# A change to a kernel

A Trainium2 kernel in Tile for eight cores. Each change is traced through the code before it is run; then its result is given, and at the end why.

## The inputs

From the reference program:

~~~python
kernel_name = 'mk_prb_d1_jaxref_r8_9a3f7e'
_drawn_inputs = setup_float32
def setup_float32(seed: int=0):
    np.random.seed(seed)
    _w = jnp.asarray
    def _L0_attn_setup():
        import jax, jax.numpy as jnp
        import numpy as np
        B, S, E, H = (4, 256, 128, 16)
        D = E // H
        def _split_heads(x):
            b, s, _ = x.shape
            return x.reshape(b, s, H, D).transpose(0, 2, 1, 3)
        key = jax.random.key(0)
        ks = jax.random.split(key, 6)
        scale = 1.0 / np.sqrt(E)
        return {'inputs': jax.random.normal(ks[0], (B, S, E), dtype=jnp.float32), 'Wq': jax.random.normal(ks[1], (E, E), dtype=jnp.float32) * scale, 'bq': jnp.zeros((E,), dtype=jnp.float32), 'Wk': jax.random.normal(ks[2], (E, E), dtype=jnp.float32) * scale, 'bk': jnp.zeros((E,), dtype=jnp.float32), 'Wv': jax.random.normal(ks[3], (E, E), dtype=jnp.float32) * scale, 'bv': jnp.zeros((E,), dtype=jnp.float32), 'Wo': jax.random.normal(ks[4], (E, E), dtype=jnp.float32) * scale, 'bo': jnp.zeros((E,), dtype=jnp.float32)}
    _L0_attn_in = _L0_attn_setup()
    def _L0_ffn_setup():
        import jax, jax.numpy as jnp
        import numpy as np
        TOP_K = 2
        key = jax.random.key(0)
        k0, k1, k2, k3, k4 = jax.random.split(key, 5)
        B, S, D, H, E = (4, 256, 128, 256, 8)
        x = jax.random.normal(k0, (B, S, D), dtype=jnp.float32)
        router_w = jax.random.normal(k1, (E, D), dtype=jnp.float32) * D ** (-0.5)
        w_gate = jax.random.normal(k2, (E, D, H), dtype=jnp.float32) * D ** (-0.5)
        w_up = jax.random.normal(k3, (E, D, H), dtype=jnp.float32) * D ** (-0.5)
        w_down = jax.random.normal(k4, (E, H, D), dtype=jnp.float32) * H ** (-0.5)
        return {'x': x, 'router_w': router_w, 'w_gate': w_gate, 'w_up': w_up, 'w_down': w_down}
    _L0_ffn_in = _L0_ffn_setup()
    _d = {'L0_attn_inputs': _L0_attn_in['inputs'], 'L0_attn_Wq': _L0_attn_in['Wq'], 'L0_attn_bq': _L0_attn_in['bq'], 'L0_attn_Wk': _L0_attn_in['Wk'], 'L0_attn_bk': _L0_attn_in['bk'], 'L0_attn_Wv': _L0_attn_in['Wv'], 'L0_attn_bv': _L0_attn_in['bv'], 'L0_attn_Wo': _L0_attn_in['Wo'], 'L0_attn_bo': _L0_attn_in['bo'], 'L0_ffn_router_w': _L0_ffn_in['router_w'], 'L0_ffn_w_gate': _L0_ffn_in['w_gate'], 'L0_ffn_w_up': _L0_ffn_in['w_up'], 'L0_ffn_w_down': _L0_ffn_in['w_down']}
    _x0 = _d['L0_attn_inputs']
    _d['L0_attn_inputs'] = jax.random.normal(jax.random.fold_in(jax.random.key(0), 1), (4, 1024, 128), dtype=_x0.dtype)
    del _x0
    return _d
def setup_float32(seed=0):
    import zlib
    import numpy as np
    out = dict(_drawn_inputs(seed))
    spreads = {'L0_attn_bq': (0.0, 0.8),
     'L0_attn_bk': (0.0, 0.8),
     'L0_attn_bv': (0.0, 0.1),
     'L0_attn_bo': (0.0, 0.1)}
    factors = {}
    for name, (base, spread) in spreads.items():
        noise = np.random.default_rng([zlib.crc32(name.encode()), seed]).standard_normal(out[name].shape)
        drawn = base * np.exp(spread * noise) if base else spread * noise
        out[name] = jnp.asarray(drawn.astype(out[name].dtype))
    for name, factor in factors.items():
        out[name] = (out[name] * factor).astype(out[name].dtype)
    return out
def setup_inputs():
    return {k: jnp.asarray(v).astype(jnp.bfloat16) for k, v in setup_float32(0).items()}
~~~

## The kernel

This version passes the check below.

~~~python
import concourse.bass as bass
from concourse import mybir
from concourse.libnrt import (
    PhysicalAddress,
    get_dma_mask_from_physical,
    logical_to_physical_core_id,
)
F32 = mybir.dt.float32
BF16 = mybir.dt.bfloat16
I32 = mybir.dt.int32
ALU = mybir.AluOpType
ACT = mybir.ActivationFunctionType
AX = mybir.AxisListType
SAFE_SCORE = 70.0
def input_shard_spec():
    return {"L0_attn_inputs": (("core_a", "core_b"), None, None)}
def _constants(nc, cp):
    ident = cp.tile([128, 128], BF16, name="ident")
    nc.gpsimd.memset(ident[:], 1.0)
    nc.gpsimd.affine_select(
        out=ident[:], in_=ident[:], compare_op=ALU.is_equal, fill=0.0,
        base=0, pattern=[[-1, 128]], channel_multiplier=1,
    )
    scr = cp.tile([128, 2], F32, name="scr")
    nc.gpsimd.memset(scr[:], 1e-5)
    vext = cp.tile([128, 8, 16, 9], BF16, name="vext")
    nc.gpsimd.memset(vext[:], 1.0)
    recv = cp.tile([128, 8, 512], BF16, name="recv")
    nc.gpsimd.memset(recv[:], 0.0)
    return ident, scr, vext, recv
def kernel(tc, ins, outs):
    nc = tc.nc
    out = outs[0]
    x_in = ins["L0_attn_inputs"]
    Wq, Wk, Wv, Wo = (ins["L0_attn_" + n] for n in ("Wq", "Wk", "Wv", "Wo"))
    bq, bk, bv, bo = (ins["L0_attn_" + n] for n in ("bq", "bk", "bv", "bo"))
    rw, wg, wu, wd = (ins["L0_ffn_" + n] for n in ("router_w", "w_gate", "w_up", "w_down"))
    PE, DVE, POOL, SP, ACTE = (
        mybir.EngineType.PE,
        mybir.EngineType.DVE,
        mybir.EngineType.Pool,
        mybir.EngineType.SP,
        mybir.EngineType.Activation,
    )
    INV = 1.0 / (8.0**0.5)
    with (
        tc.sbuf_pool(name="const", bufs=1) as cp,
        tc.sbuf_pool(name="pp", bufs=6) as ppool,
        tc.sbuf_pool(name="hp", bufs=3) as hpool,
        tc.psum_pool(name="ps", bufs=3) as ps,
        tc.psum_pool(name="pw", bufs=1) as pw,
        tc.psum_pool(name="po", bufs=1) as po,
        tc.manual_schedule(),
        tc.collective(
            replica_groups=[list(range(8))], shared_outs=[(consts := _constants(nc, cp))[3][:]], sems=3
        ) as cc,
    ):
        ident, scr, vext, recv = consts
        x_sb = cp.tile([128, 2, 4, 128], BF16, name="x_sb")
        nc.sync.dma_start(out=x_sb[:], in_=x_in[0].rearrange("(h p j) d -> p h j d", h=2, p=128, j=4))
        wqk = cp.tile([128, 2, 128], BF16, name="wqk")
        wg_sb = cp.tile([128, 8, 256], BF16, name="wg_sb")
        nc.sync.dma_start(out=wg_sb[:, 0:2], in_=wg[0:2].rearrange("e d h -> d e h"))
        nc.sync.dma_start(out=wqk[:, 1], in_=Wk[:, :])
        nc.sync.dma_start(out=wqk[:, 0], in_=Wq[:, :])
        bqk = cp.tile([128, 2], BF16, name="bqk")
        nc.scalar.dma_start(out=bqk[:, 0:1], in_=bq[:].unsqueeze(1))
        nc.scalar.dma_start(out=bqk[:, 1:2], in_=bk[:].unsqueeze(1))
        nc.sync.dma_start(out=wg_sb[:, 2:8], in_=wg[2:8].rearrange("e d h -> d e h"))
        wvo = cp.tile([128, 2, 128], BF16, name="wvo")
        nc.sync.dma_start(out=wvo[:, 0], in_=Wv[:, :])
        bvo_bc = cp.tile([128, 2, 128], BF16, name="bvo_bc")
        nc.sync.dma_start(out=bvo_bc[:, 0], in_=bv[:].unsqueeze(0).to_broadcast([128, 128]))
        rw_sb = cp.tile([8, 128], BF16, name="rw_sb")
        nc.sync.dma_start(out=rw_sb[:], in_=rw[:, :])
        wu_sb = cp.tile([128, 8, 256], BF16, name="wu_sb")
        nc.sync.dma_start(out=wu_sb[:], in_=wu[:].rearrange("e d h -> d e h"))
        nc.sync.dma_start(out=bvo_bc[:, 1], in_=bo[:].unsqueeze(0).to_broadcast([128, 128]))
        wd_sb = cp.tile([128, 8, 2, 128], BF16, name="wd_sb")
        nc.sync.dma_start(out=wd_sb[:], in_=wd[:].rearrange("e (c p) d -> p e c d", p=128))
        nc.sync.dma_start(out=wvo[:, 1], in_=Wo[:, :])
        ones = cp.tile([128, 512], BF16, name="ones")
        nc.vector.memset(ones[:], 1.0)
        half = nc.partition_id(engines=[DVE, POOL]) % 2
        bcol = cp.tile([128, 2], F32, name="bcol")
        nc.gpsimd.tensor_copy(out=bcol[:], in_=bqk[:])
        nc.scalar.activation(scr[:, 0:1], scr[:, 1:2], ACT.Sqrt)
        idv = ident[:].rearrange("p (g s d) -> p s g d", g=4, s=4)
        km = cp.tile([128, 4], F32, name="km")
        nc.vector.tensor_reduce(out=km[:], in_=idv, axis=AX.XY, op=ALU.add)
        kone = cp.tile([128, 5], F32, name="kone")
        nc.vector.tensor_reduce(out=kone[:, 0:4], in_=idv[:, :, :, 0], axis=AX.X, op=ALU.add)
        nc.vector.tensor_copy(out=kone[:, 4:5], in_=kone[:, 0:1])
        qm = cp.tile([128, 4], F32, name="qm")
        nc.vector.tensor_scalar(
            out=qm[:], in0=kone[:, 1:5], scalar1=-1.0, scalar2=1.0, op0=ALU.mult, op1=ALU.add
        )
        blk = cp.tile([128, 16], F32, name="blk")
        nc.vector.tensor_reduce(
            out=blk[:], in_=ident[:].rearrange("p (h d) -> p h d", d=8), axis=AX.X, op=ALU.add
        )
        warm = ps.tile([128, 2, 512], F32, name="warm", tag="s")
        for i in range(64):
            nc.tensor.matmul(warm[:, i % 2, 0:80], lhsT=ones[:, 0:128], rhs=ones[:, 0:80], start=True, stop=True)
        xs = cp.tile([128, 1, 4, 128], BF16, name="xs")
        stats = cp.tile([128, 2, 4, 6], F32, name="stats")
        mv = cp.tile([128, 2, 4, 2], F32, name="mv")
        rstd = cp.tile([128, 2, 4], F32, name="rstd")
        std = cp.tile([128, 4], F32, name="std")
        nmr = cp.tile([128, 4], F32, name="nmr")
        vare = cp.tile([128, 4], F32, name="vare")
        mhalf = cp.tile([128, 4], F32, name="mhalf")
        nc.vector.memset(mhalf[:], -0.5)
        xn = cp.tile([128, 2, 4, 128], BF16, name="xn")
        xnT = cp.tile([128, 2, 512], BF16, name="xnT")
        xnTm = xnT[:, 0]
        def own(h):
            return x_sb[:, bass.ds(1 - half if h else half, 1)].squeeze(1)
        def ln_apply(h, j):
            nc.vector.tensor_scalar(
                out=xn[:, h, j], in0=own(h)[:, j], scalar1=mv[:, h, j, 0:1], scalar2=rstd[:, h, j : j + 1],
                op0=ALU.subtract, op1=ALU.mult,
            )
        def bn_stats(h, js):
            for j in js:
                nc.vector.bn_stats(out=stats[:, h, j], in_=own(h)[:, j])
        def bn_aggr(h, js):
            for j in js:
                nc.vector.bn_aggr(out=mv[:, h, j], in_=stats[:, h, j])
        qc = cp.tile([128, 512], BF16, name="qc")
        kc = cp.tile([128, 2, 512], BF16, name="kc")
        qT = cp.tile([128, 4, 512], BF16, name="qT")
        kT = cp.tile([128, 4, 2, 512], BF16, name="kT")
        sg = cp.tile([128, 16, 512], BF16, name="sg")
        def xtrans(h, js, pool, tag):
            tp = pool.tile([128, len(js), 128], BF16, name="tp", tag=tag)
            for i, j in enumerate(js):
                nc.tensor.transpose(tp[:, i], xn[:, h, j], ident[:])
            return tp
        def proj(i, h, pool, tag):
            w = pool.tile([128, 512], F32, name="w", tag=tag)
            nc.tensor.matmul(w[:], lhsT=wqk[:, i], rhs=xnT[:, h], start=True, stop=True)
            return w
        def gate_silu(c0):
            gp = ps.tile([128, 2, 512], F32, name="gp", tag="s")
            for c in (c0, c0 + 1):
                nc.tensor.matmul(
                    gp[:, c - c0], lhsT=wg_sb[:, c // 2, (c % 2) * 128 : (c % 2 + 1) * 128], rhs=xnTm,
                    start=True, stop=True,
                )
            nc.scalar.activation(sg[:, c0 : c0 + 2], gp[:], ACT.Silu)
        def kset(s, h):
            nc.gpsimd.tensor_scalar(
                out=kT[:, s, h], in0=kc[:, h], scalar1=km[:, s : s + 1], scalar2=kone[:, s + 1 : s + 2],
                op0=ALU.mult, op1=ALU.add,
            )
        def qset(s):
            nc.gpsimd.tensor_scalar(
                out=qT[:, s], in0=qc[:], scalar1=qm[:, s : s + 1], scalar2=0.0, op0=ALU.mult, op1=ALU.add
            )
        def bias(eng, dst, w, i):
            eng.tensor_scalar(out=dst, in0=w[:], scalar1=1.0, scalar2=bcol[:, i : i + 1], op0=ALU.mult, op1=ALU.add)
        def flat(t):
            return t[:].rearrange("p j t -> p (j t)")
        xmT = cp.tile([128, 4, 128], BF16, name="xmT")
        rwT = cp.tile([128, 8], BF16, name="rwT")
        lgc = cp.tile([128, 5, 8], F32, name="lgc")
        lg = cp.tile([128, 4, 8], F32, name="lg")
        mw = cp.tile([128, 4, 8], F32, name="mw")
        mx8 = cp.tile([128, 4, 8], F32, name="mx8")
        rep = cp.tile([128, 4, 8], F32, name="rep")
        sel = cp.tile([128, 4, 8], F32, name="sel")
        th = cp.tile([128, 4, 8], F32, name="th")
        gs = cp.tile([128, 4], F32, name="gs")
        gate = cp.tile([128, 4, 8], BF16, name="gate")
        am = cp.tile([128, 3], F32, name="am")
        pr = cp.tile([128, 1], F32, name="pr")
        bmax = cp.tile([1, 1], F32, name="bmax")
        okf = cp.tile([1, 1], I32, name="okf")
        def amax(i, src):
            nc.vector.tensor_reduce(
                out=am[:, i : i + 1], in_=src, axis=AX.X, op=ALU.max, apply_absolute_value=True
            )
        def match(j):
            nc.vector.match_replace(out=rep[:, j], in_to_replace=mx8[:, j], in_values=lg[:, j], imm_value=-3.0e38)
        sq = lambda a, b: nc.scalar.activation(std[:, a:b], mv[:, 0, a:b, 1], ACT.Sqrt, bias=scr[:, 1:2])
        bn_stats(0, (0, 1))
        bn_aggr(0, (0, 1))
        sq(0, 2)
        bn_stats(0, (2, 3))
        bn_aggr(0, (2, 3))
        sq(2, 4)
        nc.scalar.activation(scr[:, 0:1], scr[:, 1:2], ACT.Silu)
        nc.vector.reciprocal(rstd[:, 0, 0:2], std[:, 0:2])
        ln_apply(0, 0)
        nc.vector.reciprocal(rstd[:, 0, 2:4], std[:, 2:4])
        for j in (1, 2, 3):
            ln_apply(0, j)
        tps = [xtrans(0, (0, 1), pw, "w"), xtrans(0, (2, 3), po, "o")]
        for i, tp in enumerate(tps):
            nc.vector.tensor_copy(out=xnT[:, 0, 256 * i : 256 * i + 256], in_=flat(tp))
        gate_silu(0)
        ko = proj(1, 0, po, "o")
        bn_stats(1, range(4))
        bn_aggr(1, range(4))
        nc.vector.tensor_scalar_add(vare[:], mv[:, 1, :, 1], 1e-5)
        nc.gpsimd.tensor_tensor(out=rstd[:, 1], in0=vare[:], in1=mhalf[:], op=ALU.pow)
        nc.gpsimd.tensor_tensor(out=nmr[:], in0=mv[:, 1, :, 0], in1=rstd[:, 1], op=ALU.mult)
        nc.gpsimd.tensor_scalar(out=nmr[:], in0=nmr[:], scalar1=-1.0, scalar2=0.0, op0=ALU.mult, op1=ALU.add)
        for j in (2, 3):
            nc.gpsimd.tensor_scalar(
                out=xn[:, 1, j], in0=own(1)[:, j], scalar1=rstd[:, 1, j : j + 1], scalar2=nmr[:, j : j + 1],
                op0=ALU.mult, op1=ALU.add,
            )
        gate_silu(2)
        cq = proj(0, 0, pw, "w")
        nc.vector.tensor_copy(out=xs[:, 0], in_=own(0))
        bias(nc.vector, kc[:, 0], ko, 1)
        bias(nc.vector, qc[:], cq, 0)
        gate_silu(4)
        gate_silu(6)
        for j in (0, 1):
            ln_apply(1, j)
        tr = pw.tile([128, 5, 128], BF16, name="tr", tag="w")
        for j in range(4):
            nc.tensor.transpose(tr[:, j], xs[:, 0, j], ident[:])
        nc.tensor.transpose(tr[:, 4, 0:8], rw_sb[:], ident[0:8, 0:8])
        nc.vector.tensor_copy(out=xmT[:], in_=tr[:, 0:4])
        nc.vector.tensor_copy(out=rwT[:], in_=tr[:, 4, 0:8])
        gate_silu(8)
        tp = xtrans(1, range(4), po, "o")
        gate_silu(10)
        nc.vector.tensor_copy(out=xnT[:, 1], in_=flat(tp))
        ko = proj(1, 1, pw, "w")
        w = po.tile([128, 5, 8], F32, name="w", tag="o")
        for j in range(4):
            nc.tensor.matmul(w[:, j], lhsT=xmT[:, j], rhs=rwT[:], start=True, stop=True)
        nc.tensor.matmul(w[:, 4], lhsT=ones[:, 0:128], rhs=rwT[:], start=True, stop=True)
        amax(0, qc[:])
        amax(1, kc[:, 0])
        bias(nc.vector, kc[:, 1], ko, 1)
        nc.vector.tensor_copy(out=lgc[:], in_=w[:])
        amax(2, kc[:, 1])
        nc.vector.tensor_tensor(
            out=mw[:], in0=mv[:, 0, :, 0].unsqueeze(2).to_broadcast([128, 4, 8]),
            in1=lgc[:, 4].unsqueeze(1).to_broadcast([128, 4, 8]), op=ALU.mult,
        )
        nc.vector.scalar_tensor_tensor(
            out=pr[:], in0=am[:, 1:2], scalar=am[:, 2:3], in1=am[:, 0:1], op0=ALU.max, op1=ALU.mult
        )
        nc.vector.tensor_tensor(out=lg[:], in0=lgc[:, 0:4], in1=mw[:], op=ALU.subtract)
        gate_silu(12)
        gate_silu(14)
        kset(0, 0)
        for s, h in ((0, -1), (1, 0), (1, -1), (0, 1), (1, 1), (2, 0), (2, 1), (2, -1), (3, 0), (3, 1), (3, -1)):
            qset(s) if h < 0 else kset(s, h)
        bd_ps = po.tile([1, 16], F32, name="bd_ps", tag="o")
        nc.tensor.matmul(bd_ps[:], lhsT=pr[:], rhs=blk[:], start=True, stop=True)
        nc.vector.tensor_tensor(
            out=lg[:], in0=lg[:], in1=rstd[:, 0].unsqueeze(2).to_broadcast([128, 4, 8]), op=ALU.mult
        )
        nc.vector.reduce_max(out=bmax[:], in_=bd_ps[:], axis=AX.X)
        nc.vector.tensor_scalar(out=okf[:], in0=bmax[:], scalar1=SAFE_SCORE / INV, scalar2=None, op0=ALU.is_le)
        def vproj(h):
            w = (po if h else pw).tile([128, 512], F32, name="w", tag="o" if h else "w")
            for j in range(4):
                nc.tensor.matmul(
                    w[:, j * 128 : (j + 1) * 128], lhsT=xnT[:, h, j * 128 : (j + 1) * 128], rhs=wvo[:, 0],
                    start=True, stop=True,
                )
            return w
        def vbias(h, w):
            nc.vector.tensor_tensor(
                out=vext[:, 4 * h : 4 * h + 4, :, 0:8],
                in0=w[:].rearrange("p (b h d) -> p b h d", h=16, d=8),
                in1=bvo_bc[:, 0].rearrange("p (h d) -> p h d", d=8).unsqueeze(1).to_broadcast([128, 4, 16, 8]),
                op=ALU.add,
            )
        gT = cp.tile([8, 512], BF16, name="gT")
        gD = nc.dram_tensor("gD", [8, 512], BF16)
        gB = cp.tile([128, 8, 512], BF16, name="gB")
        xge = cp.tile([128, 8, 512], BF16, name="xge")
        xbo = cp.tile([128, 4, 128], F32, name="xbo")
        def gate_bc():
            w = pw.tile([8, 512], F32, name="w", tag="w")
            for j in range(4):
                nc.tensor.matmul(
                    w[:, j * 128 : (j + 1) * 128], lhsT=gate[:, j], rhs=ident[:], start=True, stop=True
                )
            nc.vector.tensor_copy(out=gT[:], in_=w[:])
            nc.sync.dma_start(out=gD[:], in_=gT[:])
            for e in range(0, 8, 4):
                nc.sync.dma_start(
                    out=gB[:, e : e + 4], in_=gD[e : e + 4].unsqueeze(0).to_broadcast([128, 4, 512])
                )
            nc.gpsimd.tensor_tensor(
                out=xbo[:], in0=xs[:, 0], in1=bvo_bc[:, 1].unsqueeze(1).to_broadcast([128, 4, 128]), op=ALU.add
            )
        def scale_x(e):
            nc.vector.tensor_tensor(out=xge[:, e], in0=gB[:, e], in1=xnTm, op=ALU.mult)
        hT = cp.tile([128, 16, 512], BF16, name="hT")
        def up(c):
            w = pw.tile([128, 512], F32, name="w", tag="w")
            nc.tensor.matmul(
                w[:], lhsT=wu_sb[:, c // 2, (c % 2) * 128 : (c % 2 + 1) * 128],
                rhs=xnTm if c < NPLAIN else xge[:, c // 2], start=True, stop=True,
            )
            nc.vector.tensor_tensor(out=hT[:, c], in0=sg[:, c], in1=w[:], op=ALU.mult)
        def scale_h(c):
            nc.gpsimd.tensor_tensor(out=hT[:, c], in0=hT[:, c], in1=gB[:, c // 2], op=ALU.mult)
        res = cp.tile([128, 4, 128], F32, name="res")
        accs = {}
        def down_mm(out, j, c, start, stop):
            nc.tensor.matmul(
                out, lhsT=hT[:, c, j * 128 : (j + 1) * 128], rhs=wd_sb[:, c // 2, c % 2],
                start=start, stop=stop, skip_group_check=True,
            )
        def down(hf, j, c, start=False, stop=False):
            if start:
                accs[hf] = pw.tile([128, 2, 128], F32, name="acc", tag="w")
            down_mm(accs[hf][:, j % 2], j, c, start, stop)
            if stop:
                nc.vector.tensor_tensor(
                    out=res[:, 2 * hf : 2 * hf + 2], in0=accs[hf][:], in1=xbo[:, 2 * hf : 2 * hf + 2], op=ALU.add
                )
        def down_o(c):
            down_mm(o_ps[0][:, 288:416], 0, c, False, False)
        def down_o_end():
            nc.vector.tensor_tensor(out=xbo[:, 0], in0=o_ps[0][:, 288:416], in1=xbo[:, 0], op=ALU.add)
        nc.scalar.activation(scr[:, 0:1], scr[:, 1:2], ACT.Exp)
        nc.scalar.activation(th[:], lg[:], ACT.Tanh, scale=0.5)
        NPLAIN = 4
        vw = [vproj(0), vproj(1)]
        pieces = [(slice(0, 2), slice(0, 128)), (slice(2, 4), slice(0, 64)), (slice(2, 4), slice(64, 128))]
        sizes = [256, 128, 128]
        quads = [(p, s, i) for p, n in enumerate(sizes) for s in range(4) for i in range(n // 64)]
        NQ = len(quads)
        last = {p: max(k for k, t in enumerate(quads) if t[0] == p) for p in range(3)}
        o_ps = {}
        outb = cp.tile([128, 4, 128], BF16, name="outb")
        at = cp.tile([128, 4, 16, 8], BF16, name="at")
        atT = cp.tile([128, 4, 128], BF16, name="atT")
        def scores(k, st=None):
            p, s, i = quads[k]
            n = sizes[p]
            tiles, rows = pieces[p]
            st = st or [ps.tile([128, 2, 512], F32, name="st", tag="s") for _ in range(2)]
            m = 512 // n
            for b in range(m):
                kb = m * i + b
                for g in range(4):
                    nc.tensor.matmul(
                        st[g // 2][:, g % 2, b * n : (b + 1) * n].rearrange("p (j r) -> p j r", j=2),
                        lhsT=kT[32 * g : 32 * g + 32, s, kb // 4, (kb % 4) * 128 : (kb % 4 + 1) * 128],
                        rhs=qT[32 * g : 32 * g + 32, s].rearrange("p (j r) -> p j r", j=4)[:, tiles, rows],
                        start=True, stop=True,
                    )
            return st
        nxt = scores(0)
        ok = nc.values_load(okf[0:1, 0:1], engines=[PE, DVE], min_val=0, max_val=1)
        with tc.If(ok == 0, preferred_fallthrough_block=False):
            for j in range(4):
                nm = hpool.tile([128, 4, 4, 32], BF16, name="nm")
                nc.vector.memset(nm[:], 0.0)
                for h in range(16):
                    g, s = divmod(h, 4)
                    r = 8 * ((s + 1) % 4)
                    sc = ps.tile([128, 2, 512], F32, name="sc", tag="s")
                    for kk in range(2):
                        nc.tensor.matmul(
                            sc[:, kk],
                            lhsT=qT[32 * g : 32 * g + 32, s, j * 128 : (j + 1) * 128],
                            rhs=kT[32 * g : 32 * g + 32, s, kk],
                            start=True, stop=True,
                        )
                    nc.vector.tensor_reduce(
                        out=nm[:, s, g, r : r + 1], in_=sc[:], axis=AX.XY, op=ALU.max, negate=True,
                    )
                nt = ps.tile([128, 4, 128], BF16, name="nt", tag="s")
                for s in range(4):
                    nc.tensor.transpose(nt[:, s], nm[:, s].rearrange("p g c -> p (g c)"), ident[:])
                nc.vector.tensor_tensor(
                    out=qT[:, :, j * 128 : (j + 1) * 128], in0=qT[:, :, j * 128 : (j + 1) * 128],
                    in1=nt[:], op=ALU.add,
                )
            scores(0, nxt)
        def pvmul(k, pts):
            p, s, i = quads[k]
            n = sizes[p]
            m = 512 // n
            nj, j0 = n // 128, (0, 2, 3)[p]
            fresh = p not in o_ps
            if fresh:
                o_ps[p] = po.tile([128, 512], F32, name="o_ps", tag="o")
            o4 = o_ps[p][:, 0 : 144 * nj].rearrange("p (j h d) -> p j h d", j=nj, h=16)
            for g in range(4):
                h = 4 * g + s
                for b in range(m):
                    for j in range(nj):
                        nc.tensor.matmul(
                            o4[:, j, h],
                            lhsT=pts[g // 2][:, g % 2, b * n + j * 128 : b * n + (j + 1) * 128],
                            rhs=vext[:, m * i + b, h],
                            start=fresh, stop=(k == last[p] and g == 3 and b == m - 1 and j == nj - 1),
                            skip_group_check=True,
                        )
                        fresh = False
            if i == n // 64 - 1:
                o = o4.rearrange("p j (g s) d -> p j g s d", s=4)[:, :, :, s]
                a = at[:, j0 : j0 + nj].rearrange("p j (g s) d -> p j g s d", s=4)[:, :, :, s]
                rl = hpool.tile([128, nj, 4, 1], F32, name="rl")
                nc.vector.reciprocal(rl[:], o[:, :, :, 8:9])
                nc.vector.tensor_tensor(
                    out=a, in0=o[:, :, :, 0:8], in1=rl[:].to_broadcast([128, nj, 4, 8]), op=ALU.mult
                )
        def attr(p):
            j0, nj = (0, 2, 3)[p], sizes[p] // 128
            atp = pw.tile([128, nj, 128], BF16, name="atp", tag="w")
            for j in range(nj):
                nc.tensor.transpose(atp[:, j], at[:, j0 + j].rearrange("p h d -> p (h d)"), ident[:])
            nc.vector.tensor_copy(out=atT[:, j0 : j0 + nj], in_=atp[:])
        def finish(p):
            tiles, rows = pieces[p]
            q0, n = (0, 256, 384)[p], sizes[p] // 2
            aT = atT[:].rearrange("p j t -> p (j t)")
            w = pw.tile([128, 2, 128], F32, name="w", tag="w")
            for j in range(2):
                nc.tensor.matmul(
                    w[rows, j], lhsT=aT[:, q0 + j * n : q0 + (j + 1) * n], rhs=wvo[:, 1], start=True, stop=True
                )
            nc.vector.tensor_tensor(out=outb[rows, tiles], in0=w[rows], in1=res[rows, tiles], op=ALU.add)
        ov = out[:].rearrange("b (h p j) d -> p (b h) (j d)", h=2, p=128, j=4)
        def gather(p):
            tiles, rows = pieces[p]
            cols = slice(tiles.start * 128, tiles.stop * 128)
            mine = outb[:].rearrange("p j d -> p (j d)")[rows, cols]
            nc.sync.dma_start(out=ov[rows, 0, cols], in_=mine)
            for arm in tc.SwitchCoreId([POOL], n=128):
                base = arm.logical - arm.logical % 8
                phys = [logical_to_physical_core_id(base + k, arm.node_id_4) % 128 for k in range(8)]
                masks = [get_dma_mask_from_physical(phys[k], phys[0]) for k in range(8)]
                r = arm.logical % 8
                if r == 0:
                    if p == 0:
                        cc.wait_entry_barrier(synchronizes=[recv[:]])
                    cc.wait_inc(
                        cc.sems[p], sum(m.bit_count() for m in masks[1:]), acquire=[recv[rows, :, cols]]
                    )
                else:
                    to = PhysicalAddress.from_phys(phys[0], node_id=arm.node_id_4)
                    cc.remote_dma(
                        recv[rows, r, cols], mine,
                        remote_sem=cc.sems[p], pid=to.pnc, routing_id=to.rid, dma_engine_mask=masks[r],
                    )
            nc.sync.dma_start(out=ov[rows, 1:8, cols], in_=recv[rows, 1:8, cols])
        def gates():
            for j in range(4):
                nc.vector.max(out=mx8[:, j], in_=lg[:, j])
            vbias(0, vw[0])
            nc.vector.memset(mx8[:, :, 2:8], 3.0e38)
            for j in range(4):
                match(j)
            nc.vector.tensor_scalar(out=th[:], in0=th[:], scalar1=1.0, scalar2=0.5, op0=ALU.add, op1=ALU.mult)
            nc.vector.tensor_tensor(out=sel[:], in0=rep[:], in1=lg[:], op=ALU.not_equal)
            vbias(1, vw[1])
            nc.vector.tensor_tensor(out=th[:], in0=th[:], in1=sel[:], op=ALU.mult)
            nc.vector.reduce_sum(out=gs[:], in_=th[:], axis=AX.X)
            nc.vector.tensor_scalar_add(gs[:], gs[:], 1e-10)
            nc.vector.reciprocal(gs[:], gs[:])
            nc.vector.tensor_tensor(
                out=gate[:], in0=th[:], in1=gs[:].unsqueeze(2).to_broadcast([128, 4, 8]), op=ALU.mult
            )
        late = {
            1: [(gate_bc,)],
            2: [(up, 0)],
            3: [(up, 1)],
            4: [(up, 2)],
            5: [(up, 3)] + [(scale_x, e) for e in range(2, 5)],
            6: [(scale_h, c) for c in range(4)] + [(scale_x, e) for e in range(5, 8)],
        }
        ups = [(up, c) for c in range(NPLAIN, 16)]
        ahead = {9: (4, 5), 10: (6, 0), 11: (7, 1), 13: (2, 3, 8), 14: (9, 10), 15: (11,)}
        side = []
        for hf in range(2):
            units = [(j, c) for c in range(16) for j in (2 * hf, 2 * hf + 1) if j or c > 11]
            side += ["late"] + [(down, hf, j, c, i == 0, i == len(units) - 1) for i, (j, c) in enumerate(units)]
            if hf == 0:
                side += ["next", "late", (attr, 0), "next", "late", (finish, 0), (gather, 0), "next"]
            else:
                side += ["next", "late", (attr, 1), "next", "late", (finish, 1), (gather, 1)]
        def run(items, budget, late=True):
            while items and budget > 0:
                it = items[0]
                if it == "late" and not late:
                    return
                items.pop(0)
                if it == "next":
                    return
                if type(it) is tuple:
                    it[0](*it[1:])
                    budget -= it[0] is down
        gates()
        prev = None
        for k in range(NQ):
            sts, pts = nxt, []
            for st in sts:
                pt = ppool.tile([128, 2, 512], BF16, name="pt")
                nc.scalar.activation(pt[:], st[:], ACT.Exp, scale=INV)
                pts.append(pt)
            if prev is not None:
                pvmul(*prev)
                if prev[0] == last[0]:
                    down_o_end()
            prev = (k, pts)
            for c in ahead.get(k, ()):
                down_o(c)
            if not ups:
                run(side, 2, late=False)
            if k + 1 < NQ:
                nxt = scores(k + 1)
            for f, *a in late.get(k, []):
                f(*a)
            if k > NPLAIN + 1:
                if ups:
                    f, c = ups.pop(0)
                    f(c)
                else:
                    run(side, 4)
        assert not side
        pvmul(*prev)
        attr(2)
        finish(2)
        gather(2)
~~~

## The check

Each version is built for the chip and then run in the instruction-level simulator with its race detector on. The run must end, and the outputs must be finite and agree with the reference within bounds. A version can fail by a data race, a semaphore race, a deadlock, NaN or inf, wrong values, a read of memory that it has not written, or a refusal by the build. The simulator fills memory that was never written with NaN and refuses most reads of bytes that still belong to an earlier tile. Tile gives a tile its slot at its first write; tiles of one tag take their slots in the order in which the code first writes them, while other ready work may be reordered; a deadlock over slots is found when the kernel is built. The race detector takes semaphore waits and drains, with what follows from them, as order. Queue order serves between TensorE's matmuls and transposes, except in the row-tile case below; on another engine it does not order a compute instruction's write after an earlier compute instruction's read, whatever the distance. It also counts as data races, when nothing orders them, two engines on one PSUM bank and 32-partition quadrant, reads included; two matmuls from different row tiles of one tiling mode into one bank and quadrant; and two Pool instructions in which different Q7 cores both read or both write the same 16 partitions, the cores being counted from each operand's start partition. A wait on an engine's compute instruction covers its earlier compute instructions. Most reads of SBUF or PSUM bytes last written under another tensor's name are refused, padding included.

## Change 1, to the kernel above

~~~diff
--- before.py
+++ after.py
@@ -13,7 +13,7 @@
 AX = mybir.AxisListType
 SAFE_SCORE = 70.0
 def input_shard_spec():
-    return {"L0_attn_inputs": (("core_a", "core_b"), None, None)}
+    return {"L0_attn_inputs": (("core_a", "core_b"), "hbm", None)}
 def _constants(nc, cp):
     ident = cp.tile([128, 128], BF16, name="ident")
     nc.gpsimd.memset(ident[:], 1.0)
@@ -24,10 +24,10 @@
     scr = cp.tile([128, 2], F32, name="scr")
     nc.gpsimd.memset(scr[:], 1e-5)
     vext = cp.tile([128, 8, 16, 9], BF16, name="vext")
-    nc.gpsimd.memset(vext[:], 1.0)
+    nc.gpsimd.memset(vext[:, :, :, 8:9], 1.0)
     recv = cp.tile([128, 8, 512], BF16, name="recv")
-    nc.gpsimd.memset(recv[:], 0.0)
-    return ident, scr, vext, recv
+    xnTo = cp.tile([128, 512], BF16, name="xnTo")
+    return ident, scr, vext, recv, xnTo
 def kernel(tc, ins, outs):
     nc = tc.nc
     out = outs[0]
@@ -52,12 +52,13 @@
         tc.psum_pool(name="po", bufs=1) as po,
         tc.manual_schedule(),
         tc.collective(
-            replica_groups=[list(range(8))], shared_outs=[(consts := _constants(nc, cp))[3][:]], sems=3
+            replica_groups=[list(range(8))],
+            shared_outs=[(consts := _constants(nc, cp))[3][:], consts[4][:]], sems=4,
         ) as cc,
     ):
-        ident, scr, vext, recv = consts
-        x_sb = cp.tile([128, 2, 4, 128], BF16, name="x_sb")
-        nc.sync.dma_start(out=x_sb[:], in_=x_in[0].rearrange("(h p j) d -> p h j d", h=2, p=128, j=4))
+        ident, scr, vext, recv, xnTo = consts
+        xs = cp.tile([128, 4, 128], BF16, name="xs")
+        nc.sync.dma_start(out=xs[:], in_=x_in[0].rearrange("(p j) d -> p j d", j=4))
         wqk = cp.tile([128, 2, 128], BF16, name="wqk")
         wg_sb = cp.tile([128, 8, 256], BF16, name="wg_sb")
         nc.sync.dma_start(out=wg_sb[:, 0:2], in_=wg[0:2].rearrange("e d h -> d e h"))
@@ -81,9 +82,7 @@
         nc.sync.dma_start(out=wvo[:, 1], in_=Wo[:, :])
         ones = cp.tile([128, 512], BF16, name="ones")
         nc.vector.memset(ones[:], 1.0)
-        half = nc.partition_id(engines=[DVE, POOL]) % 2
         bcol = cp.tile([128, 2], F32, name="bcol")
-        nc.gpsimd.tensor_copy(out=bcol[:], in_=bqk[:])
         nc.scalar.activation(scr[:, 0:1], scr[:, 1:2], ACT.Sqrt)
         idv = ident[:].rearrange("p (g s d) -> p s g d", g=4, s=4)
         km = cp.tile([128, 4], F32, name="km")
@@ -102,53 +101,46 @@
         warm = ps.tile([128, 2, 512], F32, name="warm", tag="s")
         for i in range(64):
             nc.tensor.matmul(warm[:, i % 2, 0:80], lhsT=ones[:, 0:128], rhs=ones[:, 0:80], start=True, stop=True)
-        xs = cp.tile([128, 1, 4, 128], BF16, name="xs")
-        stats = cp.tile([128, 2, 4, 6], F32, name="stats")
-        mv = cp.tile([128, 2, 4, 2], F32, name="mv")
-        rstd = cp.tile([128, 2, 4], F32, name="rstd")
+        stats = cp.tile([128, 4, 6], F32, name="stats")
+        mv = cp.tile([128, 4, 2], F32, name="mv")
+        rstd = cp.tile([128, 4], F32, name="rstd")
         std = cp.tile([128, 4], F32, name="std")
-        nmr = cp.tile([128, 4], F32, name="nmr")
-        vare = cp.tile([128, 4], F32, name="vare")
-        mhalf = cp.tile([128, 4], F32, name="mhalf")
-        nc.vector.memset(mhalf[:], -0.5)
-        xn = cp.tile([128, 2, 4, 128], BF16, name="xn")
-        xnT = cp.tile([128, 2, 512], BF16, name="xnT")
-        xnTm = xnT[:, 0]
-        def own(h):
-            return x_sb[:, bass.ds(1 - half if h else half, 1)].squeeze(1)
-        def ln_apply(h, j):
+        xn = cp.tile([128, 4, 128], BF16, name="xn")
+        xnTm = cp.tile([128, 512], BF16, name="xnTm")
+        xnT = (xnTm, xnTo)
+        def ln_stats(a, b):
+            for j in range(a, b):
+                nc.vector.bn_stats(out=stats[:, j], in_=xs[:, j])
+            for j in range(a, b):
+                nc.vector.bn_aggr(out=mv[:, j], in_=stats[:, j])
+            nc.scalar.activation(std[:, a:b], mv[:, a:b, 1], ACT.Sqrt, bias=scr[:, 1:2])
+        def ln_apply(j):
             nc.vector.tensor_scalar(
-                out=xn[:, h, j], in0=own(h)[:, j], scalar1=mv[:, h, j, 0:1], scalar2=rstd[:, h, j : j + 1],
+                out=xn[:, j], in0=xs[:, j], scalar1=mv[:, j, 0:1], scalar2=rstd[:, j : j + 1],
                 op0=ALU.subtract, op1=ALU.mult,
             )
-        def bn_stats(h, js):
-            for j in js:
-                nc.vector.bn_stats(out=stats[:, h, j], in_=own(h)[:, j])
-        def bn_aggr(h, js):
-            for j in js:
-                nc.vector.bn_aggr(out=mv[:, h, j], in_=stats[:, h, j])
         qc = cp.tile([128, 512], BF16, name="qc")
         kc = cp.tile([128, 2, 512], BF16, name="kc")
         qT = cp.tile([128, 4, 512], BF16, name="qT")
         kT = cp.tile([128, 4, 2, 512], BF16, name="kT")
         sg = cp.tile([128, 16, 512], BF16, name="sg")
-        def xtrans(h, js, pool, tag):
+        def xtrans(js, pool, tag):
             tp = pool.tile([128, len(js), 128], BF16, name="tp", tag=tag)
             for i, j in enumerate(js):
-                nc.tensor.transpose(tp[:, i], xn[:, h, j], ident[:])
+                nc.tensor.transpose(tp[:, i], xn[:, j], ident[:])
             return tp
         def proj(i, h, pool, tag):
             w = pool.tile([128, 512], F32, name="w", tag=tag)
-            nc.tensor.matmul(w[:], lhsT=wqk[:, i], rhs=xnT[:, h], start=True, stop=True)
+            nc.tensor.matmul(w[:], lhsT=wqk[:, i], rhs=xnT[h][:], start=True, stop=True)
             return w
-        def gate_silu(c0):
-            gp = ps.tile([128, 2, 512], F32, name="gp", tag="s")
-            for c in (c0, c0 + 1):
+        def gate_silu(c0, nc_, t0, nt):
+            gp = ps.tile([128, nc_, nt], F32, name="gp", tag="s")
+            for c in range(c0, c0 + nc_):
                 nc.tensor.matmul(
-                    gp[:, c - c0], lhsT=wg_sb[:, c // 2, (c % 2) * 128 : (c % 2 + 1) * 128], rhs=xnTm,
-                    start=True, stop=True,
-                )
-            nc.scalar.activation(sg[:, c0 : c0 + 2], gp[:], ACT.Silu)
+                    gp[:, c - c0], lhsT=wg_sb[:, c // 2, (c % 2) * 128 : (c % 2 + 1) * 128],
+                    rhs=xnTm[:, t0 : t0 + nt], start=True, stop=True,
+                )
+            nc.scalar.activation(sg[:, c0 : c0 + nc_, t0 : t0 + nt], gp[:], ACT.Silu)
         def kset(s, h):
             nc.gpsimd.tensor_scalar(
                 out=kT[:, s, h], in0=kc[:, h], scalar1=km[:, s : s + 1], scalar2=kone[:, s + 1 : s + 2],
@@ -160,6 +152,23 @@
             )
         def bias(eng, dst, w, i):
             eng.tensor_scalar(out=dst, in0=w[:], scalar1=1.0, scalar2=bcol[:, i : i + 1], op0=ALU.mult, op1=ALU.add)
+        def arms():
+            for arm in tc.SwitchCoreId([POOL], n=128):
+                base = arm.logical - arm.logical % 8
+                yield arm, arm.logical % 8, [
+                    logical_to_physical_core_id(base + k, arm.node_id_4) % 128 for k in range(8)
+                ]
+        def swap():
+            for arm, r, phys in arms():
+                to = PhysicalAddress.from_phys(phys[r ^ 1], node_id=arm.node_id_4)
+                cc.remote_dma(
+                    xnTo[:], xnTm[:], remote_sem=cc.sems[3], pid=to.pnc, routing_id=to.rid,
+                    dma_engine_mask=get_dma_mask_from_physical(phys[r], phys[r ^ 1]),
+                )
+                cc.wait_entry_barrier(synchronizes=[recv[:], xnTo[:]])
+                cc.wait_inc(
+                    cc.sems[3], get_dma_mask_from_physical(phys[r ^ 1], phys[r]).bit_count(), acquire=[xnTo[:]]
+                )
         def flat(t):
             return t[:].rearrange("p j t -> p (j t)")
         xmT = cp.tile([128, 4, 128], BF16, name="xmT")
@@ -183,81 +192,64 @@
             )
         def match(j):
             nc.vector.match_replace(out=rep[:, j], in_to_replace=mx8[:, j], in_values=lg[:, j], imm_value=-3.0e38)
-        sq = lambda a, b: nc.scalar.activation(std[:, a:b], mv[:, 0, a:b, 1], ACT.Sqrt, bias=scr[:, 1:2])
-        bn_stats(0, (0, 1))
-        bn_aggr(0, (0, 1))
-        sq(0, 2)
-        bn_stats(0, (2, 3))
-        bn_aggr(0, (2, 3))
-        sq(2, 4)
+        ln_stats(0, 2)
+        ln_stats(2, 4)
+        nc.scalar.copy(out=bcol[:], in_=bqk[:])
         nc.scalar.activation(scr[:, 0:1], scr[:, 1:2], ACT.Silu)
-        nc.vector.reciprocal(rstd[:, 0, 0:2], std[:, 0:2])
-        ln_apply(0, 0)
-        nc.vector.reciprocal(rstd[:, 0, 2:4], std[:, 2:4])
-        for j in (1, 2, 3):
-            ln_apply(0, j)
-        tps = [xtrans(0, (0, 1), pw, "w"), xtrans(0, (2, 3), po, "o")]
-        for i, tp in enumerate(tps):
-            nc.vector.tensor_copy(out=xnT[:, 0, 256 * i : 256 * i + 256], in_=flat(tp))
-        gate_silu(0)
+        nc.vector.reciprocal(rstd[:, 0:2], std[:, 0:2])
+        ln_apply(0)
+        ln_apply(1)
+        nc.vector.reciprocal(rstd[:, 2:4], std[:, 2:4])
+        ta = xtrans((0, 1), pw, "w")
+        ln_apply(2)
+        nc.vector.tensor_copy(out=xnTm[:, 0:256], in_=flat(ta))
+        ln_apply(3)
+        gate_silu(0, 4, 0, 256)
+        tb = xtrans((2, 3), po, "o")
+        nc.vector.tensor_copy(out=xnTm[:, 256:512], in_=flat(tb))
+        swap()
+        gate_silu(0, 4, 256, 256)
         ko = proj(1, 0, po, "o")
-        bn_stats(1, range(4))
-        bn_aggr(1, range(4))
-        nc.vector.tensor_scalar_add(vare[:], mv[:, 1, :, 1], 1e-5)
-        nc.gpsimd.tensor_tensor(out=rstd[:, 1], in0=vare[:], in1=mhalf[:], op=ALU.pow)
-        nc.gpsimd.tensor_tensor(out=nmr[:], in0=mv[:, 1, :, 0], in1=rstd[:, 1], op=ALU.mult)
-        nc.gpsimd.tensor_scalar(out=nmr[:], in0=nmr[:], scalar1=-1.0, scalar2=0.0, op0=ALU.mult, op1=ALU.add)
-        for j in (2, 3):
-            nc.gpsimd.tensor_scalar(
-                out=xn[:, 1, j], in0=own(1)[:, j], scalar1=rstd[:, 1, j : j + 1], scalar2=nmr[:, j : j + 1],
-                op0=ALU.mult, op1=ALU.add,
-            )
-        gate_silu(2)
         cq = proj(0, 0, pw, "w")
-        nc.vector.tensor_copy(out=xs[:, 0], in_=own(0))
         bias(nc.vector, kc[:, 0], ko, 1)
         bias(nc.vector, qc[:], cq, 0)
-        gate_silu(4)
-        gate_silu(6)
-        for j in (0, 1):
-            ln_apply(1, j)
+        gate_silu(4, 2, 0, 512)
         tr = pw.tile([128, 5, 128], BF16, name="tr", tag="w")
         for j in range(4):
-            nc.tensor.transpose(tr[:, j], xs[:, 0, j], ident[:])
+            nc.tensor.transpose(tr[:, j], xs[:, j], ident[:])
         nc.tensor.transpose(tr[:, 4, 0:8], rw_sb[:], ident[0:8, 0:8])
+        gate_silu(6, 2, 0, 512)
+        ko = proj(1, 1, po, "o")
+        bias(nc.vector, kc[:, 1], ko, 1)
         nc.vector.tensor_copy(out=xmT[:], in_=tr[:, 0:4])
         nc.vector.tensor_copy(out=rwT[:], in_=tr[:, 4, 0:8])
-        gate_silu(8)
-        tp = xtrans(1, range(4), po, "o")
-        gate_silu(10)
-        nc.vector.tensor_copy(out=xnT[:, 1], in_=flat(tp))
-        ko = proj(1, 1, pw, "w")
-        w = po.tile([128, 5, 8], F32, name="w", tag="o")
+        gate_silu(8, 2, 0, 512)
+        w = pw.tile([128, 5, 8], F32, name="w", tag="w")
         for j in range(4):
             nc.tensor.matmul(w[:, j], lhsT=xmT[:, j], rhs=rwT[:], start=True, stop=True)
         nc.tensor.matmul(w[:, 4], lhsT=ones[:, 0:128], rhs=rwT[:], start=True, stop=True)
         amax(0, qc[:])
         amax(1, kc[:, 0])
-        bias(nc.vector, kc[:, 1], ko, 1)
+        gate_silu(10, 2, 0, 512)
         nc.vector.tensor_copy(out=lgc[:], in_=w[:])
         amax(2, kc[:, 1])
         nc.vector.tensor_tensor(
-            out=mw[:], in0=mv[:, 0, :, 0].unsqueeze(2).to_broadcast([128, 4, 8]),
+            out=mw[:], in0=mv[:, :, 0].unsqueeze(2).to_broadcast([128, 4, 8]),
             in1=lgc[:, 4].unsqueeze(1).to_broadcast([128, 4, 8]), op=ALU.mult,
         )
         nc.vector.scalar_tensor_tensor(
             out=pr[:], in0=am[:, 1:2], scalar=am[:, 2:3], in1=am[:, 0:1], op0=ALU.max, op1=ALU.mult
         )
         nc.vector.tensor_tensor(out=lg[:], in0=lgc[:, 0:4], in1=mw[:], op=ALU.subtract)
-        gate_silu(12)
-        gate_silu(14)
+        gate_silu(12, 2, 0, 512)
+        gate_silu(14, 2, 0, 512)
         kset(0, 0)
         for s, h in ((0, -1), (1, 0), (1, -1), (0, 1), (1, 1), (2, 0), (2, 1), (2, -1), (3, 0), (3, 1), (3, -1)):
             qset(s) if h < 0 else kset(s, h)
         bd_ps = po.tile([1, 16], F32, name="bd_ps", tag="o")
         nc.tensor.matmul(bd_ps[:], lhsT=pr[:], rhs=blk[:], start=True, stop=True)
         nc.vector.tensor_tensor(
-            out=lg[:], in0=lg[:], in1=rstd[:, 0].unsqueeze(2).to_broadcast([128, 4, 8]), op=ALU.mult
+            out=lg[:], in0=lg[:], in1=rstd[:].unsqueeze(2).to_broadcast([128, 4, 8]), op=ALU.mult
         )
         nc.vector.reduce_max(out=bmax[:], in_=bd_ps[:], axis=AX.X)
         nc.vector.tensor_scalar(out=okf[:], in0=bmax[:], scalar1=SAFE_SCORE / INV, scalar2=None, op0=ALU.is_le)
@@ -265,7 +257,7 @@
             w = (po if h else pw).tile([128, 512], F32, name="w", tag="o" if h else "w")
             for j in range(4):
                 nc.tensor.matmul(
-                    w[:, j * 128 : (j + 1) * 128], lhsT=xnT[:, h, j * 128 : (j + 1) * 128], rhs=wvo[:, 0],
+                    w[:, j * 128 : (j + 1) * 128], lhsT=xnT[h][:, j * 128 : (j + 1) * 128], rhs=wvo[:, 0],
                     start=True, stop=True,
                 )
             return w
@@ -294,16 +286,16 @@
                     out=gB[:, e : e + 4], in_=gD[e : e + 4].unsqueeze(0).to_broadcast([128, 4, 512])
                 )
             nc.gpsimd.tensor_tensor(
-                out=xbo[:], in0=xs[:, 0], in1=bvo_bc[:, 1].unsqueeze(1).to_broadcast([128, 4, 128]), op=ALU.add
+                out=xbo[:], in0=xs[:], in1=bvo_bc[:, 1].unsqueeze(1).to_broadcast([128, 4, 128]), op=ALU.add
             )
         def scale_x(e):
-            nc.vector.tensor_tensor(out=xge[:, e], in0=gB[:, e], in1=xnTm, op=ALU.mult)
+            nc.vector.tensor_tensor(out=xge[:, e], in0=gB[:, e], in1=xnTm[:], op=ALU.mult)
         hT = cp.tile([128, 16, 512], BF16, name="hT")
         def up(c):
             w = pw.tile([128, 512], F32, name="w", tag="w")
             nc.tensor.matmul(
                 w[:], lhsT=wu_sb[:, c // 2, (c % 2) * 128 : (c % 2 + 1) * 128],
-                rhs=xnTm if c < NPLAIN else xge[:, c // 2], start=True, stop=True,
+                rhs=xnTm[:] if c < NPLAIN else xge[:, c // 2], start=True, stop=True,
             )
             nc.vector.tensor_tensor(out=hT[:, c], in0=sg[:, c], in1=w[:], op=ALU.mult)
         def scale_h(c):
@@ -435,14 +427,9 @@
             cols = slice(tiles.start * 128, tiles.stop * 128)
             mine = outb[:].rearrange("p j d -> p (j d)")[rows, cols]
             nc.sync.dma_start(out=ov[rows, 0, cols], in_=mine)
-            for arm in tc.SwitchCoreId([POOL], n=128):
-                base = arm.logical - arm.logical % 8
-                phys = [logical_to_physical_core_id(base + k, arm.node_id_4) % 128 for k in range(8)]
+            for arm, r, phys in arms():
                 masks = [get_dma_mask_from_physical(phys[k], phys[0]) for k in range(8)]
-                r = arm.logical % 8
                 if r == 0:
-                    if p == 0:
-                        cc.wait_entry_barrier(synchronizes=[recv[:]])
                     cc.wait_inc(
                         cc.sems[p], sum(m.bit_count() for m in masks[1:]), acquire=[recv[rows, :, cols]]
                     )
~~~

### Trace

1. Hunks in order.
- `input_shard_spec`: dim 1 of the input gains "hbm", so each core holds 512 rows.
- `_constants`: the vext memset narrows to `[:, :, :, 8:9]`, the recv memset goes, and `xnTo` [128, 512] BF16 arrives with no memset.
- Collective: a second shared output, `sems=4`.
- Loads: `x_sb` goes and `xs` [128, 4, 128] is loaded directly.
- `half` goes, and the `bcol` copy moves from Pool to ScalarE.
- LayerNorm: the second half, `nmr`, `vare`, `mhalf` and `own` go. `xnT` becomes the tuple `(xnTm, xnTo)`.
- `gate_silu` takes a chunk count and a token range; tag "s".
- `arms()` and `swap()` are new, and `swap()` uses `cc.sems[3]`.
- Front part reordered: tags "w" and "o", `proj(1, 1)` on po, router tile on pw.
- `vproj`, `gate_bc`, `scale_x` and `up` take the new names.
- `gather`: uses `arms()` and loses its entry barrier.

2. Input rows. The old load split 1024 rows as `(h p j)` and `own(0)` took h = `partition_id % 2`. The new load is `"(p j) d -> p j d"` over 512 rows, p = 128, j = 4. Row h*512 + 4p + j lands at the same (p, j). Output slot r is `(b h)`, r = 2b + h, so the partner is r ^ 1. The mesh order that puts "hbm" on the low bit is not printed. The old spec left that axis replicated and chose the half by id % 2, which agrees with it.

3. Narrow vext memset. Who writes columns 0:8? `vbias(0)` writes blocks 0:4 and `vbias(1)` blocks 4:8, `:, 0:8`. Column 8 comes from the memset. `pvmul` reads `vext[:, m * i + b, h]`, all nine columns, after `gates()` has written both. Every byte has a writer under this name; closed.

4. PSUM shape of `gate_silu(0, 4, 0, 256)`. The tile is 4*256*4 = 4096 bytes, two banks, as `[128, 2, 512]` was. Chunks 0 and 1 fill bank 0 at bytes 0 and 1024; chunks 2 and 3 fill bank 1. Does the second `start=True` in a bank harm the first? The Trainium skill's PSUM page says that clearing removes written-bits and not data, and no chunk accumulates a second time. The sum stays 3*2 + 1 + 1 = 8 banks. The two calls fill `sg[:, 0:4, 0:256]` and `sg[:, 0:4, 256:512]`; the pairs at 4 to 14 fill the rest.

5. Is there a slot cycle on the one-buffer tags? Tag "w": ta, cq, tr, router w, vproj(0). Tag "o": tb, ko for h=0, ko for h=1, bd_ps, vproj(1).
- ta is read by the xnTm[0:256] copy before cq is written. tb is read before the first ko.
- DVE runs `bias(kc0)`, `bias(qc)`, `bias(kc1)`, the xmT and rwT copies, amax, lgc.
- PE runs ko, cq, silu 4, tr, silu 6, ko for h=1, silu 8, router w.
- ko for h=1 needs `bias(kc0)`, which is earlier on DVE. Router w needs the rwT copy, behind `bias(kc1)`, which needs ko for h=1, earlier on PE. No cycle.

6. ScalarE and DVE. `ln_stats(0, 2)` gives std[0:2] from mv[0:2], then `ln_stats(2, 4)` the rest. `reciprocal(rstd[:, 0:2])` precedes `ln_apply(0)` and `ln_apply(1)`; `rstd[:, 2:4]` precedes 2 and 3. bcol is written by `nc.scalar.copy` before either bias reads it, and bqk comes from two DMAs. All operands are legal for their engines. The later uses `mv[:, :, 0]` and `rstd[:]` match the new shapes.

7. `swap()`. Core r sends xnTm to xnTo on r ^ 1 and increments that core's `sems[3]` through mask(phys[r], phys[r^1]). The receiver waits for `mask(phys[r ^ 1], phys[r]).bit_count()`, the mask its partner used, so the counts agree. Only the partner increments `sems[3]`; gather uses sems 0 to 2. Core 0: sends to 1, waits for 1. Core 5: sends to 4, waits for 4. Core 7: sends to 6, waits for 6.
Could two partners hang? Each Pool queue issues its send ahead of its wait, and the only data the send needs is the local xnTm, which depends on no remote data. No cycle.

8. Is the remote write ordered with anything on the destination? xnTo has no local write; its readers, `proj(1, 1, ...)` and `vproj(1)`, follow `acquire=[xnTo[:]]`. xnTm is not rewritten after the send. The send stands before the `wait_entry_barrier` line. In the kernel before, the senders' arms held no such wait at all, only `remote_dma`, so any readiness wait of the send is inside that call, which is not printed. With no local write left on recv or xnTo, there is no data for an early send to collide with.

9. Gather on core 0. `wait_inc` on `cc.sems[p]` acquires `recv[rows, :, cols]`, and the next DMA reads slots 1 to 7. Slots 1..7 are each written by the core of that index. For p = 0, cols 0:256, all rows; p = 1, rows 0:64, cols 256:512; p = 2, rows 64:128. Every byte read on core 0 has arrived. Slot 0 is not read. The lost barrier at p == 0 now runs in `swap()`, with recv in `synchronizes`, earlier on Pool.

10. Gather on cores 1 to 7. Who writes recv there? The sender's arm is `cc.remote_dma(recv[rows, r, cols], mine, ... pid=to.pnc`, with `to` built from `phys[0]`. Its destination is core 0's memory, so the local recv of core 3 gets nothing. After the arms, outside them, stands `nc.sync.dma_start(out=ov[rows, 1:8, cols], in_=recv[rows, 1:8, cols])`. It runs on all eight cores.
Before the change `nc.gpsimd.memset(recv[:], 0.0)` gave those bytes zeros. The diff removes it and puts no writer in its place. Does any other line write recv? `swap()` only names it in `synchronizes=[recv[:]`, a wait; its transfer and acquire concern xnTo.
On core 3 at p = 0, the DMA reads 128 partitions * 7 slots * 256 elements, none ever written. The bytes are NaN by the simulator's fill, and the DMA names them as its source for that core's out in ov slots 1 to 7. The acquire does not help: it stands in the r == 0 arm only, and no data lands in recv on the other cores.

11. Could that read be harmless? Cores 1 to 7 held zeros in those slots in the passing version, so those outputs are evidently not compared with the reference as full results. The check as stated nevertheless fails a version for a read of memory that it has not written. Whether the simulator reports a DMA's source on a core other than 0 is not decided by a printed line.

12. Remaining places. `scale_x` and `up` use `xnTm[:]`, same shape. `xbo` takes `xs[:]`, [128, 4, 128], matching. Key order changes nothing in the softmax, as vext blocks 4:8 and `kc[:, 1]` both come from xnTo. SBUF use falls.

13. Weighing. Values on core 0, slots, banks and semaphore counts hold. The one fault found, certain on every schedule, is the unwritten recv read on cores 1 to 7 at `gather(0)`. A NaN in those outputs would be met later, if at all. The forecast is a failure by a read of never-written memory, with some doubt because those cores' outputs seem not to be compared.

Verdict before the run: it reads memory that it has not written, or goes out of bounds (chance of passing: 35 in 100).

### Result

The version read memory that it had not written, or went out of bounds.

~~~text
concourse.bass_interp.WorkerFailure: Worker process crashed during simulation: 2 (exit code 1), 3 (exit code 1), 4 (exit code 1), 5 (exit code 1), 6 (exit code 1), 7 (exit code 1), 8 (exit code 1)
Worker 2 raised RuntimeError: Attempt to read data for sbuf tensor recv_121 (id: 9) accessed memory that's uninitialized
(The other workers' errors are in this exception's `raised`, and on stderr.)
~~~

## Trying a fix

Step 10 found this fault. The message's `recv_121` is the tile `recv`, read uninitialized by workers 2 to 8, likely cores 1 to 7. The repair tried here supplies a local writer before the collective: the deleted `nc.gpsimd.memset(recv[:], 0.0)` returns in `_constants`; the rest of the change stays.

~~~diff
--- before.py
+++ after.py
@@ -27,4 +27,5 @@
     nc.gpsimd.memset(vext[:, :, :, 8:9], 1.0)
     recv = cp.tile([128, 8, 512], BF16, name="recv")
+    nc.gpsimd.memset(recv[:], 0.0)
     xnTo = cp.tile([128, 512], BF16, name="xnTo")
     return ident, scr, vext, recv, xnTo
~~~

The memset writes every byte of `recv` on every core before the collective opens, so the output DMA reads zeros or arrived slots. It is again a local write that remote writes on core 0 must follow, and `recv` stays in `shared_outs` and in the barrier's `synchronizes`. No tile or PSUM bank is added. The remaining risk is a race or wrong value around the early send of `swap()` that the crash hid, which weighs less than the closed fault. Chance of passing: 82 in 100.

The patched version passed the check.

The message prints the error of worker 2 alone; that workers 3 to 8 failed on the same read is inferred from the code, their crashes and this pass. The pass confirms that `recv` was the fault and that no second one hid behind it in the simulator; the patched version was not run on a chip. The patch cures the fault: the senders again store zeros. It gives up one line of the change, the dropped Pool memset, and also fills slot 0, which the output DMA does not read. `xnTo` needs no like line: on every core the partner's send fills all of it, and its readers follow its acquire.

## Why change 1 failed

The deciding rule comes from the check: for most reads, memory must be written before it is read; here that holds on each core by itself. Before the change the memset in `_constants` gave every core's `recv` a local writer, so the store after the arms was safe on the senders too.

On a chip the senders would presumably store leftover SBUF bytes in their own output slots 1 to 7. The passing version stores zeros there, so the code suggests that these slots are not compared, and harm on a chip is unclear.

The trace in hindsight. The forecast was right, and by the real cause. Step 10 decided it.

One ground is false: step 7 has each Pool queue issue its send ahead of its wait, but `cc.wait_inc` by default only declares the coming count and holds no engine. The later accesses of `xnTo` on that core, in `proj(1, 1, ...)` and `vproj(1)`, wait for the count. Its conclusion stands: the only data the send needs is the local `xnTm`, and the patched version ran without a deadlock. Recounted: 7 slots of 256 elements on 128 partitions at `gather(0)`; two banks for the four-chunk gate tile; 3*2 + 1 + 1 = 8 banks.

Step 11's doubt, whether a DMA source on a core other than the first is checked, is settled by the message. Step 2 rested on an unprinted mesh order and step 8 on the inside of `remote_dma`; the patched version's pass supports both in the simulator only. Step 11's "evidently not compared" remains an inference.

To carry over. When a change removes the memset of a buffer that peers fill remotely, list for each core which slots actually arrive there or are written locally, and check every read, inside the per-core arms and outside them, against that list.
